# A change to a kernel

A Trainium2 kernel in raw Bass. Each change is traced through the code before it is run; then its result is given, and at the end why.

## The inputs

From the reference program:

~~~python
kernel_name = 'mk_adj_preln_d2_adj_256_422be1'
~~~

The reference program's inputs, by name, type and shape:

~~~text
x: float32 [64, 256, 256]
adj: float32 [64, 256, 256]
L0_gnn_W: float32 [256, 256]
L0_gnn_b: float32 [256]
L1_gnn_w_se: float32 [3, 256]
L1_gnn_b_se: float32 [3]
L1_gnn_conv1_w: float32 [256, 256, 1]
L1_gnn_bn1_g: float32 [256]
L1_gnn_bn1_b: float32 [256]
L1_gnn_bn1_m: float32 [256]
L1_gnn_bn1_v: float32 [256]
L1_gnn_conv2_w: float32 [256, 256, 17]
L1_gnn_bn2_g: float32 [256]
L1_gnn_bn2_b: float32 [256]
L1_gnn_bn2_m: float32 [256]
L1_gnn_bn2_v: float32 [256]
L1_gnn_w_msg: float32 [256, 256]
L1_gnn_b_msg: float32 [256]
L1_gnn_w_ih: float32 [768, 512]
L1_gnn_b_ih: float32 [768]
L1_gnn_w_hh: float32 [768, 256]
L1_gnn_b_hh: float32 [768]
~~~

## The kernel

This version passes the check below. Parts that the changes do not touch are left out, as marked.

~~~python
import math
from contextlib import ExitStack
import numpy as np
import concourse.bass as bass
from concourse import mybir
F32 = mybir.dt.float32
F32R = mybir.dt.float32r
ACT = mybir.ActivationFunctionType
ALU = mybir.AluOpType
AX_X = mybir.AxisListType.X
NT = 80
NF = NT // 2
TILE = 64
EPS = 1e-5
TINY = 1e-30
def bins():
    return [(0, False), (NF, False)] + [(f, im) for f in range(1, NF) for im in (False, True)]
def spectrum_rows(s, inverse=False):
    out = []
    for f, im in bins():
        v = -np.sin(2 * np.pi * f * s / NT) if im else np.cos(2 * np.pi * f * s / NT)
        out.append(v * ((1.0 if f in (0, NF) else 2.0) / NT) if inverse else v)
    return np.stack(out, axis=1)
def dft_table():
    out = np.zeros((2 * TILE, 2 * NT))
    for j in range(2):
        out[j * TILE:j * TILE + TILE, j * NT:j * NT + NT] = spectrum_rows(np.arange(TILE))
    return out.astype(np.float32)
REACHED = ((0, 72), (0, 136), (56, 200), (120, 256), (184, 256))
GT_COLUMNS = sum(end - first for first, end in REACHED)
def idft_table():
    g = np.zeros((4 * NT, 4 * TILE + 16))
    for j in range(4):
        g[j * NT:j * NT + NT, j * TILE:j * TILE + NT] = spectrum_rows(np.arange(NT) - 8, True).T
    out = np.concatenate([g[64 * q:64 * q + 64, first + 8:end + 8] for q, (first, end) in enumerate(REACHED)], axis=1)
    return np.concatenate([out, out]).astype(np.float32)
def tap_table():
    k = np.arange(17) - 8
    out = np.zeros((7, 17, 4, 20, 7))
    for r, (f, im) in enumerate(bins()):
        re, imag = np.cos(2 * np.pi * k * f / NT), np.sin(2 * np.pi * k * f / NT)
        v = re if f in (0, NF) else imag - re if im else -imag - re
        for o in range(7):
            out[o, :, r // 20, r % 20, o] = v
    return out.reshape(119, 560).astype(np.float32)
class Place:
    def __init__(self, nc, at):
        self.nc, self.at = nc, at
    def __call__(self, name, shape, dt=F32):
        t = self.nc.alloc_sbuf_tensor_at(name, shape, dt, offset=self.at)
        self.at += -(-4 * math.prod(shape[1:]) // 32) * 32
        return t
    def hl(self, name, shape):
        return [self(f"{name}{h}", shape, F32R) for h in "hl"]
class Engine:
    def __init__(self, e):
        self.e, self.past = e, {}
    def wait_ge(self, sem, v):
        if v > self.past.get(sem.name, 0):
            self.past[sem.name] = v
            self.e.wait_ge(sem, v)
def mm3(lhs, rhs, o, first, last, pairs):
    n = 3 * len(pairs)
    i = 0
    for l, r in pairs:
        for a, c in ((0, 0), (0, 1), (1, 0)):
            yield lhs[a][l], rhs[c][r], o, first and i == 0, last and i == n - 1
            i += 1
def multiply(e, steps):
    for l, r, o, start, stop in steps:
        done = e.matmul(o, l, r, start=start, stop=stop, skip_group_check=True)
    return done
NAMES = """
half one ident_in col_in eye2_in w0_in b0_in tt_in w1_in se_in bm_in ft_in gt_in tap0 tap1 s2w s2t
consts crs diag rows normrow w1s chi clo ones taps
ldx0 ldx1 lda0 lda1 lat0 lat1 st0 ag0a ag0 deg0 degm rs0 dd sd sbias hd ah agg aghi aglo
out0 u x2 sx20 sx21 st1 ag1a ag1 rs1 n1b xn xnt xt sxt xxhi xxlo s uvf uvh uv cm0 cm1 tcm0 tcm1 h1 mshi mslo
dist af am axhi axlo nmp nm snm dft0 dft1 xe0 xe1 sxa0 sxa1 sxb0 sxb1
unit wev wevd lxh0 lxh1 xsum xhi xlo wsum wpart whi0 whi wlo frq com mt ye sy0 sy1 sy2 sy3
lwg0 lwg1 lwg2 lwg3 lwg4 lwg5 wghi wg ly0 ly1 ly2 lxn0 lxn1 lnm0 lnm1 nmhi nmlov nmlop xnhi xnlov xnlop
idf xct xchi xclo ghn gr gin gz gn tr v w nn tz dl e oo lx20 lx21 ot osb so0 so1
""".split()
def gnn_kernel(nc, x, adj, adjt, w0t, w1mt, wset, wgt, w2r, bc, cols, ftab, gtab, ttab, eye, out):
    NB = x.shape[0]
    NP, NG = NB // 2, NB // 4
    NW = -(-256 // 7)
    UNITS = 2 * -(-NW // 3)
    x_v = x.rearrange("b (t p) c -> b p t c", p=128)
    adj_v = adj.rearrange("b (t p) m -> b p t m", p=128)
    adjt_v = adjt.rearrange("b (t p) m -> b p t m", p=128)
    blocked = "(p n) (j i) (h q k) -> p h q i n j k"
    out_v = out.rearrange(blocked, n=2, i=32, h=2, k=32)
    x2_d = nc.dram_tensor("x2_d", (NB, 256, 256), F32, kind="Internal").ap()
    xh_d = nc.dram_tensor("xh_d", (128, 2, NF // 2, NG, 64), F32, kind="Internal").ap()
    xn_d = nc.dram_tensor("xn_d", (NP, 128, 2, 2, 256), F32, kind="Internal").ap()
    x2_v = x2_d.rearrange(blocked, n=2, i=32, h=2, k=32)
    y_d = nc.dram_tensor("y_d", (NB, 4 * NT, 256), F32, kind="Internal").ap()
    s2_d = nc.dram_tensor("s2_d", (256,), F32, kind="Internal").ap()
    nm_d = nc.dram_tensor("nm_d", (NB, 128, 512), F32, kind="Internal").ap()
    with ExitStack() as ctx:
        S = {n: ctx.enter_context(nc.semaphore(n)) for n in NAMES}
        P = [ctx.enter_context(nc.psum_tensor(f"P{i}", [128, 512], F32)) for i in range(8)]
        keep = Place(nc, -(-nc.sbuf_base // 64) * 64)
        ident = keep("ident", [128, 128])
        col = keep("col", [128, 32])
        cold = keep("cold", [128, 24])
        gt = keep("gt", [128, GT_COLUMNS])
        bse, low_u, low_v = col[:, 28:29], col[:, 29:30], col[:, 30:31]
        b2, hrz, hn_b, n_b = cold[:, 6:8], cold[:, 8:12], cold[:, 12:14], col[:, 20:22]
        tt_w = keep("tt_w", [119, 560])
        third = Place(nc, keep.at)
        taps = keep("taps", [119, NW, 256])
        wg = third.hl("wg", [128, 6, 768])
# ... lines 114 to 119 left out
        p1, p2, p3 = Place(nc, keep.at), Place(nc, keep.at), Place(nc, keep.at)
        ft = p1("ft", [128, 2 * NT])
        hd = [p1(f"hd{i}", [128, 2, 256]) for i in range(2)]
        ah = [p1(f"ah{i}", [128, 512]) for i in range(2)]
        w0 = p1.hl("w0", [128, 2, 256])
        w1m = p1.hl("w1m", [128, 2, 512])
        wse = p1.hl("wse", [128, 2, 128])
        b0 = p1("b0", [128, 256])
        b1m = p1("b1m", [128, 512])
        half = p1("half", [128, 4])
        guard = p1("guard", [128, 4])
        s2t = p1("s2t", [119, NW])
        sm = [p1(f"sm{i}", [128, 64]) for i in range(7)]
        ag = p1.hl("ag", [128, 512])
        xn = p1("xn", [128, 2, 256])
        xt = p1("xt", [128, 512])
        xx = p1.hl("xx", [128, 512])
        p1.at = spectra_at = keep.at + 40960
        xs = [p1(f"x{i}", [128, 2, 256]) for i in range(5)]
        a_ = [p1(f"a{i}", [128, 2, 256]) for i in range(2)]
        eye2 = p1("eye2", [128, 512])
        at = [p1(f"at{i}", [128, 512]) for i in range(7)]
        x2 = [p1(f"x2{i}", [128, 2, 256]) for i in range(2)]
        uvf = p1("uvf", [128, 2, 256])
        stage = Place(nc, p1.at)
        st_w0 = stage("st_w0", [128, 2, 256])
        st_w1 = stage("st_w1", [128, 2, 512])
        st_se = stage("st_se", [128, 2, 128])
        ones = stage("ones", [128, 128])
        diag = stage("diag", [128, 4, 128])
        s1r = stage("s1r", [128, 256])
        ms = p1.hl("ms", [128, 2, 256])
        ax = p1.hl("ax", [128, 512])
        nm = p1("nm", [128, 512])
        uvh = p1("uvh", [128, 2, 256], F32R)
        uv = p1("uv", [128, 2, 256], F32R)
        tcm = p1("tcm", [128, 2, 512])
        h1 = [p1(f"h1{i}", [128, 2, 256]) for i in range(2)]
        af = p1("af", [128, 512])
        xst = [p1(f"xst{i}", [128, 2, NT, 16]) for i in range(2)]
        wf.append(p2("wf1", [128, 20, 2, 256]))
        assert p2.at == spectra_at
        xl = [p2(f"xl{i}", [128, 32, 64]) for i in range(2)]
        xh = [p2.hl(f"xh{i}", [128, 2, 2, 256]) for i in range(3)]
        wh = [p2.hl(f"wh{i}", [128, 2, 2, 256]) for i in range(3)]
        xsum = [p2(f"xsum{i}", [128, 2, 256]) for i in range(3)]
        wsum = [p2(f"wsum{i}", [128, 2, 256]) for i in range(3)]
        mt = [p2(f"mt{i}", [128, 256]) for i in range(2)]
        yo = [p2(f"yo{i}", [128, 512]) for i in range(4)]
        xnx.append(p3.hl("xnx1", [128, 2, 512]))
        yt = [p3(f"yt{i}", [128, 5, 128]) for i in range(3)]
        nmx = [p3.hl(f"nmx{i}", [128, 2, 512]) for i in range(2)]
        xct = [p3(f"xct{i}", [128, 2, 256]) for i in range(2)]
        xcx = [p3.hl(f"xcx{i}", [128, 2, 2, 256]) for i in range(2)]
        oo = [p3(f"oo{i}", [128, 2, 2, 256]) for i in range(2)]
        tr = p3("tr", [128, 512])
        tz = p3("tz", [128, 512])
        gn = p3("gn", [128, 512])
        nn = p3("nn", [128, 512])
        ot = p3("ot", [128, 2, 256])
        x2l = [p3(f"x2l{i}", [128, 2, 2, 256]) for i in range(2)]
        DFT, OUT0, NMP, DIST, AG, SXN, CM1, CM0 = range(8)
        TURNS = NB + 11
        def loaded(b, ring):
            return 16 * (b // ring + 1)
        def parts(b):
            return min(7, 256 - 7 * b)
        def live(i, lag, n=NB):
            return 0 <= i - lag < n
        def load_x(e, b):
            e.wait_ge(S["st0"], b - 1)
            e.wait_ge(S["x2"], b - 4)
            e.e.dma_start(xs[b % 5][:, :, :], x_v[b]).then_inc(S[f"ldx{b % 2}"], 16)
        def load_adj(e, b):
            e.wait_ge(S["deg0"], b - 1)
            e.e.dma_start(a_[b % 2][:, :, :], adj_v[b]).then_inc(S[f"lda{b % 2}"], 16)
        def load_adjt(e, b):
            e.wait_ge(S["ah"], b - 1)
            e.wait_ge(S["am"], b - 6)
            e.e.dma_start(at[b % 7][:, :].rearrange("p (t m) -> p t m", t=2), adjt_v[b]).then_inc(
                S[f"lat{b % 2}"], 16)
        def store_spectra(e, k):
            g, c, r = k // 4, k % 2, k % 4 // 2
            e.wait_ge(S[f"xe{c}"], 4 * g + 4)
            e.e.dma_start(xh_d[:, c, r * NF // 4:(r + 1) * NF // 4, g, :],
                          xst[g % 2][:, c, r * NF:(r + 1) * NF, :].rearrange("p (q s) t -> p q (s t)", s=4)).then_inc(
                              S[f"sx{'ab'[r]}{g % 2}"], 16)
        def first_sync(e, i):
            if live(i, 0):
                if i + 1 < NB:
                    load_x(e, i + 1)
                    load_adj(e, i + 1)
                load_adjt(e, i)
            if live(i, 11, NB - 4):
                store_spectra(e, i - 11)
            if NB + 7 <= i < NB + 9:
                for n in range(2):
                    store_spectra(e, NB - 4 + 2 * (i - NB - 7) + n)
            if live(i, 8):
                b = i - 8
                e.wait_ge(S["nm"], b + 1)
                e.e.dma_start(nm_d[b], nm[:, :]).then_inc(S["snm"], 16)
            if live(i, 4):
                b = i - 4
                e.wait_ge(S["x2"], b + 1)
                e.e.dma_start(x2_d[b].rearrange("(t p) c -> p t c", p=128), x2[b % 2][:, :, :]).then_inc(S[f"sx2{b % 2}"], 16)
            if live(i, 5):
                b = i - 5
                e.wait_ge(S["xt"], b + 1)
                e.e.dma_start(xn_d[b // 2][:, :, b % 2, :],
                              xt[:, :].rearrange("p (c t) -> p c t", c=2)).then_inc(S["sxt"], 16)
            if live(i, 8, NW):
                j = i - 8
                n = 17 * parts(j)
                e.wait_ge(S["taps"], j - 1)
                e.e.dma_start(taps[0:n, j, :], w2r[119 * j:119 * j + n]).then_inc(S[f"tap{j % 2}"], 16)
        def spectrum_out(e, b, c):
            g, j = b // 4, b % 4
            src = P[(DFT, OUT0)[c]][:, 0:4 * NT].rearrange("p (j r) -> p r j", j=4)
            dst = xst[g % 2][:, c, :, 4 * j:4 * j + 4]
            e.wait_ge(S[f"dft{c}"], b + 1)
            for half in "ab":
                e.wait_ge(S[f"sx{half}{g % 2}"], 32 * (g // 2))
            e.e.copy(dst, src).then_inc(S[f"xe{c}"], 1)
        def relu(e, b):
            e.wait_ge(S["tcm0"], b + 1)
            e.wait_ge(S["tcm1"], b + 1)
            e.wait_ge(S["dft1"], b - 1)
            e.e.activation(h1[b % 2][:, :, :], tcm[:, :, 0:256], ACT.Relu).then_inc(S["h1"], 1)
# ... lines 249 to 325 left out
        def norm(e, m, base, done):
            st = m[:, base:base + 12].rearrange("p (t s) -> p t s", t=2)
            mv = m[:, base + 12:base + 16].rearrange("p (t s) -> p t s", t=2)
            for i in range(2):
                t = e.e.bn_aggr(mv[:, i, :], st[:, i, :])
            t.then_inc(done, 1)
        def agg_low(e, b):
            e.wait_ge(S["aghi"], b + 1)
            e.wait_ge(S["out0"], b)
            e.e.tensor_tensor(ag[1][:, :], P[AG][:, :], ag[0][:, :], ALU.subtract).then_inc(S["aglo"], 1)
# ... lines 336 to 445 left out
        def moments(e, m, base, done):
            mv = m[:, base + 12:base + 16].rearrange("p (t s) -> p s t", t=2)
            e.e.tensor_tensor(m[:, base + 16:base + 18], guard[:, 0:2], mv[:, 0, :], ALU.subtract)
            e.e.tensor_tensor(m[:, base + 18:base + 20], guard[:, 2:4], mv[:, 1, :], ALU.add).then_inc(done, 1)
        def first_gpsimd(e, i):
            if live(i, 4):
# ... lines 452 to 455 left out
                e.wait_ge(S["ag1a"], b + 1)
                e.e.tensor_tensor(m[:, 36:38], m[:, 58:60], half[:, 0:2], ALU.pow).then_inc(S["rs1"], 1)
                e.wait_ge(S["rs1"], b + 1)
                e.e.tensor_tensor(m[:, 38:40], m[:, 56:58], m[:, 36:38], ALU.mult).then_inc(S["n1b"], 1)
            if live(i, 1):
# ... lines 461 to 465 left out
                e.wait_ge(S["degm"], b + 1)
                e.e.tensor_tensor(m[:, 26:30], m[:, 18:22], half[:, 0:4], ALU.pow).then_inc(S["rs0"], 1)
                e.wait_ge(S["rs0"], b + 1)
                e.e.tensor_tensor(m[:, 30:32], m[:, 28:30], m[:, 24:26], ALU.mult).then_inc(S["dd"], 1)
                e.wait_ge(S["dd"], b + 1)
                e.e.tensor_tensor(m[:, 32:34], m[:, 26:28], m[:, 30:32], ALU.mult).then_inc(S["sd"], 1)
                e.wait_ge(S["sd"], b + 1)
                e.e.tensor_tensor(m[:, 34:36], m[:, 16:18], m[:, 32:34], ALU.mult).then_inc(S["sbias"], 1)
            if live(i, 10, NW):
                j = i - 10
                e.wait_ge(S[f"tap{j % 2}"], loaded(j, 2))
                e.wait_ge(S["s2t"], 112)
                n = 17 * parts(j)
                e.e.tensor_scalar(taps[0:n, j, :], taps[0:n, j, :], s2t[0:n, j:j + 1], None,
                                  ALU.mult).then_inc(S["taps"], 1)
            if live(i, 6):
                b = i - 6
                e.wait_ge(S["af"], b + 1)
                e.wait_ge(S[f"lat{b % 2}"], loaded(b, 2))
                e.e.tensor_tensor(af[:, :], af[:, :], at[b % 7][:, :], ALU.mult).then_inc(S["am"], 1)
                e.wait_ge(S["axhi"], b + 1)
# ... lines 487 to 576 left out
        def unit_parts(n):
            m = n % UNITS
            j = 3 * (m % (UNITS // 2))
            return m // (UNITS // 2), j, min(3, NW - j)
        ONE_BANK, EARLY = 6, 10
        UNITS_INSIDE = {NB + 3: (1,), NB + 4: (3,), NB + 5: (5,)}
        UNITS_BEHIND = {NB + 2: (0,), NB + 3: (2,), NB + 4: (4,), NB + 5: (6, 7, 8, 9)}
        def unit_bank(n):
            return AG if n < ONE_BANK else 4 + n % 4
        def units_out(e, n):
            e.wait_ge(S["wevd"], min(n, EARLY))
            e.wait_ge(S["wev"], n - EARLY)
# ... lines 589 to 623 left out
        AHEAD = 4
        def units_in(f, chunk):
            part, m = f // 10, 2 * (f % 10) + chunk
            if part == 3 or m >= 18:
                return range(0)
            first = AHEAD if part == 0 else 0
            n = UNITS - first
            first += UNITS * (part + 1)
            return range(first + n * m // 18, first + n * (m + 1) // 18)
        def load_groups(e, q, first, end):
            for c in range(2):
                e.e.dma_start(xl[q % 2][:, 16 * c + first:16 * c + end, :],
                              xh_d[:, c, q, first:end, :]).then_inc(
                                  S[f"lxh{q % 2}"], 16)
        def load_first_spectra(e):
            for name in ("x2", "hd", "deg0", "ah"):
                e.wait_ge(S[name], NB)
            e.wait_ge(S["sxa0"], 32 * (NG // 2))
            e.wait_ge(S["sxa1"], 32 * (NG // 2 - 1))
            for q in range(2):
                load_groups(e, q, 0, NG - 1)
        def load_last_spectra(e):
            e.wait_ge(S["sxa1"], 32 * (NG // 2))
            for q in range(2):
                load_groups(e, q, NG - 1, NG)
        def load_spectra(e, q):
            for name in ("sxa0", "sxa1", "sxb0", "sxb1"):
                e.wait_ge(S[name], 32 * (NG // 2))
            e.wait_ge(S["xhi"], 2 * q - 2)
            e.wait_ge(S["xlo"], 2 * q - 2)
            load_groups(e, q, 0, NG)
        def spectra_loaded(e, f):
            e.wait_ge(S[f"lxh{f // 2 % 2}"], 32 * (f // 4 + 2))
        def bin_of(f):
            return xl[f // 2 % 2][:, :, 32 * (f % 2):32 * (f % 2) + 32].rearrange("p g (q t) -> p q g t", q=2)
        def by_group(t):
            return t[:, :, :, :].rearrange("p q c (g t) -> p q (c g) t", g=16)
        def spectra_sum(e, f):
            spectra_loaded(e, f)
            e.wait_ge(S["frq"], 2 * f - 4)
            x = bin_of(f)
            e.e.tensor_tensor(xsum[f % 3][:, :, :].rearrange("p c (g t) -> p (c g) t", g=16), x[:, 0], x[:, 1],
                              ALU.add).then_inc(S["xsum"], 1)
        def spectra_hi(e, f):
            spectra_loaded(e, f)
            e.wait_ge(S["frq"], 2 * f - 4)
            e.e.copy(by_group(xh[f % 3][0]), bin_of(f)).then_inc(S["xhi"], 1)
        def spectra_lo(e, f):
            h, l = xh[f % 3]
            e.wait_ge(S["xhi"], f + 1)
            e.wait_ge(S["frq"], 2 * f - 4)
            e.e.tensor_tensor(by_group(l), bin_of(f), by_group(h), ALU.subtract).then_inc(S["xlo"], 1)
        def weights_of(f):
            return wf[f // 10 % 2][:, 2 * (f % 10):2 * (f % 10) + 2, :, :]
        IN_PSUM = 31
        def first_part(f):
            return P[6 + f % 2][:, :].rearrange("p (c o) -> p c o", c=2)
        def weights_sum(e, f):
            units_out(e, UNITS * (f // 10 + 1))
            e.wait_ge(S["wpart"], f + 1 - IN_PSUM)
            e.wait_ge(S["frq"], 2 * f - 4)
            w = weights_of(f)
            first = w[:, 0, :, :] if f < IN_PSUM else first_part(f)
            e.e.scalar_tensor_tensor(out=wsum[f % 3][:, :, :], in0=first, scalar=-1.0, in1=w[:, 1, :, :],
                                     op0=ALU.mult, op1=ALU.subtract).then_inc(S["wsum"], 1)
# ... lines 689 to 718 left out
        def main(chunk):
            return P[chunk]
        def common(chunk):
            return P[2 + chunk]
        def freq(e, f, chunk):
            n = 2 * f + chunk
            xb, wb = xh[f % 3], wh[f % 3]
            def product(o, q, k):
                return multiply(e.e, mm3([{c: x[:, q, c, 128 * chunk:128 * chunk + 128] for c in range(2)} for x in xb],
                                         [{c: w[:, k, c, :] for c in range(2)} for w in wb],
                                         o, True, True, [(0, 0), (1, 1)]))
# ... lines 730 to 742 left out
            product(main(chunk)[:, 0:256], 1 if f else 0, 0)
            product(main(chunk)[:, 256:512], 0 if f else 1, 1).then_inc(S["frq"], 1)
        def common_out(e, f, chunk):
            n = 2 * f + chunk
            e.wait_ge(S["com"], n - 1)
            e.wait_ge(S["ye"], n - 1)
            e.e.mul(mt[chunk][:, :], common(chunk)[:, 0:256], 0.5).then_inc(S["mt"], 1)
        def freq_out(e, f, chunk):
            n = 2 * f + chunk
            e.wait_ge(S["frq"], n + 1)
            e.wait_ge(S[f"sy{n % 4}"], 16 * (n // 4))
            if f == 0:
                e.e.tensor_copy(yo[n % 4][:, :], main(chunk)[:, :]).then_inc(S["ye"], 1)
                return
            e.wait_ge(S["mt"], n - 1)
            e.e.tensor_tensor(yo[n % 4][:, :].rearrange("p (q o) -> p q o", q=2),
                              main(chunk)[:, :].rearrange("p (q o) -> p q o", q=2),
                              mt[chunk][:, :].unsqueeze(1).broadcast_to((128, 2, 256)),
                              ALU.add).then_inc(S["ye"], 1)
        def freq_store(e, f, chunk):
            n = 2 * f + chunk
            e.wait_ge(S["ye"], n + 1)
            dst = y_d[32 * chunk:32 * chunk + 32].rearrange("b (j r) o -> (b j) r o", j=4)[:, 2 * f:2 * f + 2, :]
            e.e.dma_start(dst, yo[n % 4][:, :].rearrange("p (r o) -> p r o", r=2)).then_inc(S[f"sy{n % 4}"], 16)
        def load_wg(e, c):
            e.wait_ge(S["whi"], 30)
            e.wait_ge(S["wlo"], 30)
            e.e.dma_start(raw_wg[c][:, :], wgt.rearrange("(k p) n -> k p n", p=128)[c]).then_inc(S[f"lwg{c}"], 16)
        def load_y(e, b):
            e.wait_ge(S["frq"], 2 * NF)
            e.wait_ge(S["idf"], b - 2)
            for n in (b // 32, b // 32 + 2):
                e.wait_ge(S[f"sy{n}"], 16 * (2 * NF // 4))
            for o in range(2):
                e.e.dma_start(yt[b % 3][64 * o:64 * o + 64, :, :], y_d[b].rearrange("(q p) o -> p q o", p=64)[
                    :, :, 128 * o:128 * o + 128]).then_inc(S[f"ly{b % 3}"], 16)
        def load_pair(e, p):
            e.wait_ge(S["whi"], 30)
            e.wait_ge(S["wlo"], 30)
            e.wait_ge(S["dl"], 2 * (p - 1))
            e.e.dma_start(xnf[p % 2][:, :, :, :], xn_d[p]).then_inc(S[f"lxn{p % 2}"], 16)
        def load_nm(e, b):
            e.wait_ge(S["whi"], 30)
            e.wait_ge(S["wlo"], 30)
            e.wait_ge(S["nmlov"], min(b - 1, 2))
            e.wait_ge(S["nmlop"], b - 3)
            e.e.dma_start(nms[b % 2][:, :, :].rearrange("p c t -> p (c t)"), nm_d[b]).then_inc(S[f"lnm{b % 2}"], 16)
        def out_tile(p, o, q):
            return x2l[p % 2][32 * q:32 * q + 32, o, :, :].rearrange("p n (j k) -> p n j k", k=32)
        def load_x2(e, p):
            e.wait_ge(S["frq"], 2 * NF)
            e.wait_ge(S[f"so{p % 2}"], 128 * (p // 2))
            for o in range(2):
                for q in range(4):
                    e.e.dma_start(out_tile(p, o, q), x2_v[p, o, q]).then_inc(S[f"lx2{p % 2}"], 16)
        def store_out_half(e, i, quarters):
            e.wait_ge(S["osb"], 2 * NP + i)
            for q in quarters:
                e.e.dma_start(out_v[NP - 1, 1, q][:, i], out_tile(NP - 1, 1, q)[:, i]).then_inc(
                    S[f"so{(NP - 1) % 2}"], 16)
        def store_out(e, p, o, quarters):
            e.wait_ge(S["osb"], 2 * p + o + 1)
            for q in quarters:
                e.e.dma_start(out_v[p, o, q], out_tile(p, o, q)).then_inc(S[f"so{p % 2}"], 16)
        WG = (4, 5, 2, 3, 0, 1)
        def split_wg_hi(e, k):
            c = WG[k]
            e.wait_ge(S[f"lwg{c}"], 16)
            e.wait_ge(S["unit"], 4 * UNITS)
            e.e.copy(wg[0][:, c, :], raw_wg[c][:, :]).then_inc(S["wghi"], 1)
        def split_wg_lo(e, k):
            c = WG[k]
            e.wait_ge(S["wghi"], k + 1)
            e.wait_ge(S["unit"], 4 * UNITS)
            e.e.tensor_tensor(wg[1][:, c, :], raw_wg[c][:, :], wg[0][:, c, :], ALU.subtract).then_inc(S["wg"], 1)
        def split_nm_hi(e, b):
            p, n = b // 2, b % 2
            e.wait_ge(S[f"lnm{b % 2}"], loaded(b, 2))
            e.wait_ge(S["gz"], 2 * (p - 1))
            e.e.copy(nmx[p % 2][0][:, :, n * 256:n * 256 + 256], nms[b % 2][:, :, :]).then_inc(S["nmhi"], 1)
        def split_nm_lo(e, b, done):
            p, n = b // 2, b % 2
            o = [h[:, :, n * 256:n * 256 + 256] for h in nmx[p % 2]]
            e.wait_ge(S["nmhi"], b + 1)
            e.wait_ge(S["gz"], 2 * (p - 1))
            e.e.tensor_tensor(o[1], nms[b % 2][:, :, :], o[0], ALU.subtract).then_inc(done, 1)
        def split_xn_hi(e, p):
            e.wait_ge(S[f"lxn{p % 2}"], loaded(p, 2))
            e.wait_ge(S["gz"], 2 * (p - 1))
            e.e.copy(xnx[p % 2][0][:, :, :],
                     xnf[p % 2][:, :, :, :].rearrange("p c i t -> p c (i t)")).then_inc(S["xnhi"], 1)
        def split_xn_lo(e, p, done):
            o = xnx[p % 2]
            e.wait_ge(S["xnhi"], p + 1)
            e.wait_ge(S["gz"], 2 * (p - 1))
            e.e.tensor_tensor(o[1][:, :, :], xnf[p % 2][:, :, :, :].rearrange("p c i t -> p c (i t)"),
                              o[0][:, :, :], ALU.subtract).then_inc(done, 1)
        def idft_bank(b, o):
            return 4 + 2 * (b % 2) + o
        def idft(e, b):
            e.wait_ge(S[f"ly{b % 3}"], 2 * loaded(b, 3))
            e.wait_ge(S["gt_in"], 16)
            e.wait_ge(S["xct"], b - 1)
            y = yt[b % 3]
            g = 0
            for q, (first, end) in enumerate(REACHED):
                for o in range(2):
                    rows = slice(64 * o, 64 * o + 64)
                    t = e.e.matmul(P[idft_bank(b, o)][:, first:end], y[rows, q, :], gt[rows, g:g + end - first],
                                   start=q == 0, stop=q == 4, skip_group_check=True)
                g += end - first
            t.then_inc(S["idf"], 1)
        def branch_sum(e, b):
            p, n = b // 2, b % 2
            t = xct[b % 2]
            e.wait_ge(S["idf"], b + 1)
            e.wait_ge(S[f"lxn{p % 2}"], loaded(p, 2))
            e.wait_ge(S["xclo"], b - 1)
            e.wait_ge(S["xchi"], b - 1)
            for c in range(2):
                d = e.e.scalar_tensor_tensor(out=t[:, c, :], in0=P[idft_bank(b, c)][:, 0:256],
                                             scalar=b2[:, c:c + 1], in1=xnf[p % 2][:, c, n, :],
                                             op0=ALU.add, op1=ALU.add)
            d.then_inc(S["xct"], 1)
        def branch_lo(e, b):
            p, n = b // 2, b % 2
            t, o = xct[b % 2], xcx[p % 2]
            e.wait_ge(S["xchi"], b + 1)
            e.wait_ge(S["gz"], 2 * (p - 1))
            e.e.scalar_tensor_tensor(out=o[1][:, :, n, :], in0=t[:, :, :], scalar=0.0, in1=o[0][:, :, n, :],
                                     op0=ALU.max, op1=ALU.subtract).then_inc(S["xclo"], 1)
        def branch_vector(e, b):
            branch_sum(e, b)
            branch_lo(e, b)
        def branch_scalar(e, b):
            p, n = b // 2, b % 2
            e.wait_ge(S["xct"], b + 1)
            e.wait_ge(S["gz"], 2 * (p - 1))
            e.e.activation(xcx[p % 2][0][:, :, n, :], xct[b % 2][:, :, :], ACT.Relu).then_inc(S["xchi"], 1)
        HN, R, IN, Z = 0, 1, 2, 3
        LAST_Z = (Z, HN)
        def gate(e, p, o, k, n, blocks, first, last, at=0, end=512):
            xc = [h[:, :, :, :].rearrange("p c i t -> p c (i t)") for h in xcx[p % 2]]
            mov = [{**{c: xc[h][:, c, at:end] for c in range(2)},
                    **{2 + c: nmx[p % 2][h][:, c, at:end] for c in range(2)},
                    **{4 + c: xnx[p % 2][h][:, c, at:end] for c in range(2)}} for h in range(2)]
            w = [{c: h[:, c, n * 256 + o * 128:n * 256 + o * 128 + 128] for c in range(6)} for h in wg]
            return multiply(e.e, mm3(w, mov, P[k][:, 0:end - at], first, last, [(c, c) for c in blocks]))
        def gates_tensor(e, p, o, middle):
            n = 2 * p + o
            e.wait_ge(S["xnhi"], p + 1)
            e.wait_ge(S["xnlov"], 1)
            e.wait_ge(S["xnlop"], p)
            e.wait_ge(S["wg"], 2)
            e.wait_ge(S["ye"], 2 * NF - 1)
            e.wait_ge(S["gn"], n)
            if n != 1:
                gate(e, p, o, HN, 2, [4, 5], True, True).then_inc(S["ghn"], 1)
            e.wait_ge(S["ye"], 2 * NF)
            e.wait_ge(S["tr"], n)
            gate(e, p, o, R, 0, [4, 5], True, False)
            if n == 0:
                gate(e, p, o, Z, 1, [4, 5], True, False)
            e.wait_ge(S["wg"], 4)
            e.wait_ge(S["nmhi"], 2 * p + 2)
            e.wait_ge(S["nmlov"], 2)
            e.wait_ge(S["nmlop"], 2 * p)
            gate(e, p, o, R, 0, [2, 3], False, False)
            if n == 0:
# ... lines 912 to 979 left out
        def out_vector(e, p, o):
            n = 2 * p + o
            e.wait_ge(S["oo"], n + 1)
            e.wait_ge(S["osb"], n)
            e.e.transpose(ot[:, :, :], oo[p % 2][:, o, :, :]).then_inc(S["ot"], 1)
            e.wait_ge(S["ot"], n + 1)
            e.wait_ge(S[f"lx2{p % 2}"], 8 * loaded(p, 2))
            e.e.tensor_tensor(x2l[p % 2][:, o, :, :], ot[:, :, :], x2l[p % 2][:, o, :, :], ALU.add).then_inc(S["osb"], 1)
        def last_vector(e):
            p, n = NP - 1, 2 * NP - 1
            for i in range(2):
# ... lines 991 to 1002 left out
                e.wait_ge(S["ot"], n + 1 + i)
                e.wait_ge(S[f"lx2{p % 2}"], 8 * loaded(p, 2))
                e.e.tensor_tensor(x, ot[:, i, :], x, ALU.add).then_inc(S["osb"], 1)
        def first_stage_done(e):
            for name in ("nm", "nmp", "axlo", "axhi", "h1", "mslo", "cm0", "cm1", "s", "xxlo"):
                e.wait_ge(S[name], NB)
            for name in ("sx20", "sx21"):
                e.wait_ge(S[name], 16 * (NB // 2))
            for name in ("sxt", "snm"):
                e.wait_ge(S[name], 16 * NB)
            for name in ("xe0", "xe1"):
                e.wait_ge(S[name], NB)
            for name in ("sxa0", "sxa1", "sxb0"):
                e.wait_ge(S[name], 32 * (NG // 2))
        def last_spectra_stored(e):
            e.wait_ge(S["sxb1"], 32 * (NG // 2))
        block = ctx.enter_context(nc.Block())
        WG_LOADS = {30: (0,), 31: (1,), 34: (2,), 36: (3,), 38: (4, 5)}
        WG_HIGHS = {32: 0, 33: 1, 36: 2, 38: 3}
        @block.sync
        def _(sync):
            e = Engine(sync)
            load_x(e, 0)
            load_adj(e, 0)
            sync.dma_start(col[:, 0:31], cols).then_inc(S["col_in"], 16)
            load_adjt(e, 0)
            sync.dma_start(eye2[:, :], eye).then_inc(S["eye2_in"], 16)
            load_x(e, 1)
            load_adj(e, 1)
            load_adjt(e, 1)
            sync.dma_start(st_w0[:, :, :], w0t.rearrange("(k p) n -> p k n", p=128)).then_inc(S["w0_in"], 16)
            load_x(e, 2)
            load_adj(e, 2)
            sync.dma_start(ident[:, :], eye[:, 0:128]).then_inc(S["ident_in"], 16)
            sync.dma_start(b0[:, :], bc[:, 0, :]).then_inc(S["b0_in"], 16)
            first_sync(e, 2)
            sync.dma_start(st_w1[:, :, :], w1mt.rearrange("(k p) n -> p k n", p=128)).then_inc(S["w1_in"], 16)
            sync.dma_start(st_se[:, :, :], wset.rearrange("(k p) n -> p k n", p=128)).then_inc(S["se_in"], 16)
            sync.dma_start(b1m[:, 256:512], bc[:, 1, :]).then_inc(S["bm_in"], 16)
            first_sync(e, 3)
            e.wait_ge(S["consts"], 2)
            sync.dma_start(s2_d.rearrange("(h p) -> p h", p=128), cold[:, 2:4],
                           allow_slow_non_contiguous=True).then_inc(S["s2w"], 16)
            first_sync(e, 4)
            sync.dma_start(tt_w[:, :], ttab).then_inc(S["tt_in"], 16)
            first_sync(e, 5)
            sync.dma_start(ft[:, :], ftab).then_inc(S["ft_in"], 16)
            e.wait_ge(S["s2w"], 16)
            for o in range(7):
                n = NW - 1 if 7 * (NW - 1) + o >= 256 else NW
                rows = s2_d[o:7 * n + o - 6:7].unsqueeze(0).broadcast_to((17, n))
                sync.dma_start(s2t[17 * o:17 * o + 17, 0:n], rows,
                               allow_slow_non_contiguous=True).then_inc(S["s2t"], 16)
            for i in range(6, TURNS):
                first_sync(e, i)
                if i == NB + 2:
                    sync.dma_start(gt[:, :], gtab).then_inc(S["gt_in"], 16)
                if i == NB + 4:
                    load_first_spectra(e)
                if i == NB + 7:
                    load_last_spectra(e)
            first_stage_done(e)
            for f in range(NF):
                if f % 2 and (f + 3) // 2 < NF // 2:
                    load_spectra(e, (f + 3) // 2)
                for k in WG_LOADS.get(f, ()):
                    load_wg(e, WG[k])
                if f == 36:
                    load_pair(e, 0)
                if f > 37:
                    load_nm(e, f - 38)
                for chunk in range(2):
                    freq_store(e, f, chunk)
            for b in range(3):
                load_y(e, b)
            for p in range(2):
                load_x2(e, p)
            for p in range(NP):
                b = 2 * p
                if p + 1 < NP:
                    load_pair(e, p + 1)
                    load_nm(e, b + 2)
                    load_nm(e, b + 3)
                    if p == 0:
                        load_y(e, 3)
                    if b + 4 < NB:
                        load_y(e, b + 4)
                if p:
                    store_out(e, p - 1, 1, range(4))
                if p and p + 1 < NP:
                    load_x2(e, p + 1)
                store_out(e, p, 0, range(4))
                if b + 5 < NB:
                    load_y(e, b + 5)
# ... lines 1097 to 1101 left out
        def _(scalar):
            e = Engine(scalar)
            for i in range(2):
                first_scalar(e, i)
            e.wait_ge(S["w0_in"], 16)
            scalar.copy(w0[0][:, :, :], st_w0[:, :, :]).then_inc(S["chi"], 1)
            first_scalar(e, 2)
            e.wait_ge(S["ident_in"], 16)
            e.wait_ge(S["consts"], 4)
            for n, k in enumerate((0, 1, 4, 5)):
                t = scalar.activation(diag[:, n, :], ident[:, :], ACT.Copy, scale=cold[:, k:k + 1])
            t.then_inc(S["diag"], 1)
            first_scalar(e, 3)
            e.wait_ge(S["rows"], 1)
            scalar.copy(s1r[:, :], P[CM1][:, 0:256])
            scalar.copy(b1m[:, 0:256], P[CM1][:, 256:512]).then_inc(S["normrow"], 1)
            e.wait_ge(S["w1s"], 1)
            scalar.copy(w1m[0][:, :, :], st_w1[:, :, :]).then_inc(S["chi"], 1)
            e.wait_ge(S["se_in"], 16)
            scalar.copy(wse[0][:, :, :], st_se[:, :, :]).then_inc(S["chi"], 1)
            first_scalar(e, 4)
            first_scalar(e, 5)
            e.wait_ge(S["clo"], 3)
            for i in range(6, TURNS):
                first_scalar(e, i)
            for n in range(EARLY, UNITS):
                if n == UNITS - 6:
                    first_stage_done(e)
                    spectra_hi(e, 0)
                unit_out(e, n)
            for f in range(2):
                weights_hi(e, f)
# ... lines 1134 to 1174 left out
        def _(vector):
            e = Engine(vector)
            first_vector(e, 0)
            e.wait_ge(S["col_in"], 16)
            vector.tensor_scalar(cold[:, 20:24], col[:, 12:16], EPS, None, ALU.add).then_inc(S["consts"], 1)
            first_vector(e, 1)
            e.wait_ge(S["crs"], 1)
            vector.tensor_tensor(cold[:, 0:4], cold[:, 0:4], col[:, 0:4], ALU.mult).then_inc(S["consts"], 1)
            e.wait_ge(S["consts"], 2)
            vector.tensor_tensor(cold[:, 4:8], cold[:, 0:4], col[:, 8:12], ALU.mult).then_inc(S["consts"], 1)
            e.wait_ge(S["consts"], 3)
            vector.tensor_tensor(cold[:, 4:8], col[:, 4:8], cold[:, 4:8], ALU.subtract).then_inc(S["consts"], 1)
            first_vector(e, 2)
            vector.tensor_tensor(cold[:, 8:12], col[:, 16:20], col[:, 22:26], ALU.add).then_inc(S["consts"], 1)
            e.wait_ge(S["consts"], 5)
            vector.tensor_scalar(cold[:, 8:12], cold[:, 8:12], 0.5, None, ALU.mult)
            vector.tensor_scalar(cold[:, 12:14], col[:, 26:28], 0.5, None, ALU.mult)
# ... lines 1192 to 1241 left out
        def _(gpsimd):
            e = Engine(gpsimd)
            gpsimd.memset(half[:, :], -0.5)
            gpsimd.memset(guard[:, 0:2], 0.0)
            gpsimd.memset(guard[:, 2:4], EPS).then_inc(S["half"], 1)
            gpsimd.memset(ones[:, :], 1.0).then_inc(S["one"], 1)
            e.wait_ge(S["one"], 1)
            gpsimd.memset(uvf[32:64, 0, :], -0.5).then_inc(S["ones"], 1)
            e.wait_ge(S["ones"], 1)
            gpsimd.memset(uvf[64:96, 1, :], -0.5).then_inc(S["ones"], 1)
            e.wait_ge(S["half"], 1)
            e.wait_ge(S["ones"], 2)
            first_gpsimd(e, 1)
            e.wait_ge(S["consts"], 1)
            gpsimd.tensor_tensor(cold[:, 0:4], cold[:, 20:24], half[:, 0:4], ALU.pow).then_inc(S["crs"], 1)
            for i in range(2, 6):
                first_gpsimd(e, i)
# ... lines 1259 to 1275 left out
        def _(tensor):
            e = Engine(tensor)
            e.wait_ge(S["one"], 1)
            for n in range(26):
                tensor.matmul(P[CM1][:, 0:128], ones[:, :], ones[:, :], start=True, stop=True, skip_group_check=True)
            for i in range(4):
                first_tensor(e, i)
            e.wait_ge(S["diag"], 1)
            for n in range(4):
                t = tensor.matmul(P[CM1][:, n * 128:n * 128 + 128], ones[:, :], diag[:, n, :],
                                  start=True, stop=True, skip_group_check=True)
            t.then_inc(S["rows"], 1)
            first_tensor(e, 4)
            e.wait_ge(S["normrow"], 1)
            for i in range(5, TURNS):
                first_tensor(e, i)
            for n in range(EARLY, UNITS + AHEAD):
                filter_unit(e, n)
            for name in ("xe0", "xe1", "nm", "af"):
                e.wait_ge(S[name], NB)
            for f in range(NF):
                for chunk in range(2):
                    freq(e, f, chunk)
                    for n in units_in(f, chunk):
# ... lines 1300 to 1308 left out
def kernel(**inputs):
# ... lines 1310 to 1312 left out
    rows = lambda v: np.broadcast_to(v[None, :], (128, 256))
# ... lines 1314 to 1316 left out
        for k, half in enumerate(halves):
# ... lines 1318 to 1322 left out
    arrays = {
# ... lines 1324 to 1330 left out
        "w2r": a["L1_gnn_conv2_w"].transpose(0, 2, 1).reshape(256 * 17, 256),
        "bc": np.stack([rows(a[n]) for n in (
            "L0_gnn_b", "L1_gnn_b_msg")], axis=1),
        "cols": np.concatenate([by_part(a[n]) for n in (
            "L1_gnn_bn1_g", "L1_gnn_bn2_g", "L1_gnn_bn1_b", "L1_gnn_bn2_b", "L1_gnn_bn1_m", "L1_gnn_bn2_m",
            "L1_gnn_bn1_v", "L1_gnn_bn2_v", "L1_gnn_b_ih", "L1_gnn_b_hh")] + [bse], axis=1),
        "ftab": dft_table(),
        "gtab": idft_table(),
        "ttab": tap_table(),
        "eye": np.eye(256, dtype=np.float32).reshape(2, 128, 256).transpose(1, 0, 2).reshape(128, 512),
    }
    arrays = {f"in_{k}": np.ascontiguousarray(v) for k, v in arrays.items()}
    nc = bacc.Bacc("TRN2", target_bir_lowering=False, num_devices=1, dynamic_dma_scratch_size=8192)
    args = [nc.dram_tensor(n, v.shape, mybir.dt.from_np(v.dtype), kind="ExternalInput").ap()
            for n, v in arrays.items()]
    out = nc.dram_tensor("out", a["x"].shape, F32, kind="ExternalOutput").ap()
    gnn_kernel(nc, *args, out)
    r = run_bass_kernel_spmd(nc, [arrays], core_ids=[0])
    return r.results[0]["out"]
~~~

## The check

Each version is built for the chip and then run in the instruction-level simulator with its race detector on. The run must end, and the outputs must be finite and agree with the reference within bounds. A version can fail by a data race, a semaphore race, a deadlock, NaN or inf, wrong values, a read of memory that it has not written, or a refusal by the build. The simulator fills memory that was never written with NaN and refuses most reads of bytes that still belong to an earlier tile.

## Change 1, to the kernel above

~~~diff
--- before.py
+++ after.py
@@ -43,6 +43,11 @@
         for o in range(7):
             out[o, :, r // 20, r % 20, o] = v
     return out.reshape(119, 560).astype(np.float32)
+def channel_tables():
+    c = np.arange(256)
+    rows = (np.arange(119)[None, :] // 17 == (c % 7)[:, None]).astype(np.float32)
+    turns = (np.arange(-(-256 // 7))[None, :] == (c // 7)[:, None]).astype(np.float32)
+    return np.concatenate([t[h:h + 128] for h in (0, 128) for t in (rows, turns)], axis=1)
 class Place:
     def __init__(self, nc, at):
         self.nc, self.at = nc, at
@@ -71,16 +76,16 @@
         done = e.matmul(o, l, r, start=start, stop=stop, skip_group_check=True)
     return done
 NAMES = """
-half one ident_in col_in eye2_in w0_in b0_in tt_in w1_in se_in bm_in ft_in gt_in tap0 tap1 s2w s2t
+half one ident_in col_in eye2_in w0_in b0_in tt_in w1_in se_in bm_in ft_in gt_in tap0 tap1 s2_in s2t
 consts crs diag rows normrow w1s chi clo ones taps
 ldx0 ldx1 lda0 lda1 lat0 lat1 st0 ag0a ag0 deg0 degm rs0 dd sd sbias hd ah agg aghi aglo
 out0 u x2 sx20 sx21 st1 ag1a ag1 rs1 n1b xn xnt xt sxt xxhi xxlo s uvf uvh uv cm0 cm1 tcm0 tcm1 h1 mshi mslo
 dist af am axhi axlo nmp nm snm dft0 dft1 xe0 xe1 sxa0 sxa1 sxb0 sxb1
 unit wev wevd lxh0 lxh1 xsum xhi xlo wsum wpart whi0 whi wlo frq com mt ye sy0 sy1 sy2 sy3
-lwg0 lwg1 lwg2 lwg3 lwg4 lwg5 wghi wg ly0 ly1 ly2 lxn0 lxn1 lnm0 lnm1 nmhi nmlov nmlop xnhi xnlov xnlop
+lwg0 lwg1 lwg2 lwg3 lwg4 lwg5 wghi wg ly0 ly1 ly2 ly3 lxn0 lxn1 lnm0 lnm1 nmhi nmlov nmlop xnhi xnlov xnlop
 idf xct xchi xclo ghn gr gin gz gn tr v w nn tz dl e oo lx20 lx21 ot osb so0 so1
 """.split()
-def gnn_kernel(nc, x, adj, adjt, w0t, w1mt, wset, wgt, w2r, bc, cols, ftab, gtab, ttab, eye, out):
+def gnn_kernel(nc, x, adj, adjt, w0t, w1mt, wset, wgt, w2r, bc, cols, ftab, gtab, ttab, s2gv, eye, out):
     NB = x.shape[0]
     NP, NG = NB // 2, NB // 4
     NW = -(-256 // 7)
@@ -95,7 +100,6 @@
     xn_d = nc.dram_tensor("xn_d", (NP, 128, 2, 2, 256), F32, kind="Internal").ap()
     x2_v = x2_d.rearrange(blocked, n=2, i=32, h=2, k=32)
     y_d = nc.dram_tensor("y_d", (NB, 4 * NT, 256), F32, kind="Internal").ap()
-    s2_d = nc.dram_tensor("s2_d", (256,), F32, kind="Internal").ap()
     nm_d = nc.dram_tensor("nm_d", (NB, 128, 512), F32, kind="Internal").ap()
     with ExitStack() as ctx:
         S = {n: ctx.enter_context(nc.semaphore(n)) for n in NAMES}
@@ -129,6 +133,7 @@
         half = p1("half", [128, 4])
         guard = p1("guard", [128, 4])
         s2t = p1("s2t", [119, NW])
+        s2g = p1("s2g", [128, 2, 119 + NW])
         sm = [p1(f"sm{i}", [128, 64]) for i in range(7)]
         ag = p1.hl("ag", [128, 512])
         xn = p1("xn", [128, 2, 256])
@@ -167,7 +172,7 @@
         mt = [p2(f"mt{i}", [128, 256]) for i in range(2)]
         yo = [p2(f"yo{i}", [128, 512]) for i in range(4)]
         xnx.append(p3.hl("xnx1", [128, 2, 512]))
-        yt = [p3(f"yt{i}", [128, 5, 128]) for i in range(3)]
+        yt = [p3(f"yt{i}", [128, 5, 128]) for i in range(4)]
         nmx = [p3.hl(f"nmx{i}", [128, 2, 512]) for i in range(2)]
         xct = [p3(f"xct{i}", [128, 2, 256]) for i in range(2)]
         xcx = [p3.hl(f"xcx{i}", [128, 2, 2, 256]) for i in range(2)]
@@ -474,7 +479,7 @@
             if live(i, 10, NW):
                 j = i - 10
                 e.wait_ge(S[f"tap{j % 2}"], loaded(j, 2))
-                e.wait_ge(S["s2t"], 112)
+                e.wait_ge(S["s2t"], 3)
                 n = 17 * parts(j)
                 e.e.tensor_scalar(taps[0:n, j, :], taps[0:n, j, :], s2t[0:n, j:j + 1], None,
                                   ALU.mult).then_inc(S["taps"], 1)
@@ -770,12 +775,12 @@
             e.e.dma_start(raw_wg[c][:, :], wgt.rearrange("(k p) n -> k p n", p=128)[c]).then_inc(S[f"lwg{c}"], 16)
         def load_y(e, b):
             e.wait_ge(S["frq"], 2 * NF)
-            e.wait_ge(S["idf"], b - 2)
+            e.wait_ge(S["idf"], b - 3)
             for n in (b // 32, b // 32 + 2):
                 e.wait_ge(S[f"sy{n}"], 16 * (2 * NF // 4))
             for o in range(2):
-                e.e.dma_start(yt[b % 3][64 * o:64 * o + 64, :, :], y_d[b].rearrange("(q p) o -> p q o", p=64)[
-                    :, :, 128 * o:128 * o + 128]).then_inc(S[f"ly{b % 3}"], 16)
+                e.e.dma_start(yt[b % 4][64 * o:64 * o + 64, :, :], y_d[b].rearrange("(q p) o -> p q o", p=64)[
+                    :, :, 128 * o:128 * o + 128]).then_inc(S[f"ly{b % 4}"], 16)
         def load_pair(e, p):
             e.wait_ge(S["whi"], 30)
             e.wait_ge(S["wlo"], 30)
@@ -840,10 +845,10 @@
         def idft_bank(b, o):
             return 4 + 2 * (b % 2) + o
         def idft(e, b):
-            e.wait_ge(S[f"ly{b % 3}"], 2 * loaded(b, 3))
+            e.wait_ge(S[f"ly{b % 4}"], 2 * loaded(b, 4))
             e.wait_ge(S["gt_in"], 16)
             e.wait_ge(S["xct"], b - 1)
-            y = yt[b % 3]
+            y = yt[b % 4]
             g = 0
             for q, (first, end) in enumerate(REACHED):
                 for o in range(2):
@@ -1040,20 +1045,13 @@
             sync.dma_start(st_se[:, :, :], wset.rearrange("(k p) n -> p k n", p=128)).then_inc(S["se_in"], 16)
             sync.dma_start(b1m[:, 256:512], bc[:, 1, :]).then_inc(S["bm_in"], 16)
             first_sync(e, 3)
-            e.wait_ge(S["consts"], 2)
-            sync.dma_start(s2_d.rearrange("(h p) -> p h", p=128), cold[:, 2:4],
-                           allow_slow_non_contiguous=True).then_inc(S["s2w"], 16)
             first_sync(e, 4)
-            sync.dma_start(tt_w[:, :], ttab).then_inc(S["tt_in"], 16)
+            sync.dma_start(s2g[:, :, :].rearrange("p h j -> p (h j)"), s2gv).then_inc(S["s2_in"], 16)
             first_sync(e, 5)
             sync.dma_start(ft[:, :], ftab).then_inc(S["ft_in"], 16)
-            e.wait_ge(S["s2w"], 16)
-            for o in range(7):
-                n = NW - 1 if 7 * (NW - 1) + o >= 256 else NW
-                rows = s2_d[o:7 * n + o - 6:7].unsqueeze(0).broadcast_to((17, n))
-                sync.dma_start(s2t[17 * o:17 * o + 17, 0:n], rows,
-                               allow_slow_non_contiguous=True).then_inc(S["s2t"], 16)
-            for i in range(6, TURNS):
+            first_sync(e, 6)
+            sync.dma_start(tt_w[:, :], ttab).then_inc(S["tt_in"], 16)
+            for i in range(7, TURNS):
                 first_sync(e, i)
                 if i == NB + 2:
                     sync.dma_start(gt[:, :], gtab).then_inc(S["gt_in"], 16)
@@ -1073,7 +1071,7 @@
                     load_nm(e, f - 38)
                 for chunk in range(2):
                     freq_store(e, f, chunk)
-            for b in range(3):
+            for b in range(4):
                 load_y(e, b)
             for p in range(2):
                 load_x2(e, p)
@@ -1083,8 +1081,6 @@
                     load_pair(e, p + 1)
                     load_nm(e, b + 2)
                     load_nm(e, b + 3)
-                    if p == 0:
-                        load_y(e, 3)
                     if b + 4 < NB:
                         load_y(e, b + 4)
                 if p:
@@ -1120,7 +1116,13 @@
             e.wait_ge(S["se_in"], 16)
             scalar.copy(wse[0][:, :, :], st_se[:, :, :]).then_inc(S["chi"], 1)
             first_scalar(e, 4)
+            e.wait_ge(S["s2_in"], 16)
+            for h in range(2):
+                t = scalar.activation(s2g[:, h, 119:119 + NW], s2g[:, h, 119:119 + NW], ACT.Copy, scale=cold[:, 2 + h:3 + h])
+            t.then_inc(S["s2t"], 1)
             first_scalar(e, 5)
+            e.wait_ge(S["s2t"], 2)
+            scalar.copy(s2t[:, :], P[NMP][0:119, 0:NW]).then_inc(S["s2t"], 1)
             e.wait_ge(S["clo"], 3)
             for i in range(6, TURNS):
                 first_scalar(e, i)
@@ -1287,6 +1289,11 @@
             t.then_inc(S["rows"], 1)
             first_tensor(e, 4)
             e.wait_ge(S["normrow"], 1)
+            e.wait_ge(S["s2t"], 1)
+            for h in range(2):
+                t = tensor.matmul(P[NMP][0:119, 0:NW], s2g[:, h, 0:119], s2g[:, h, 119:119 + NW],
+                                  start=h == 0, stop=h == 1, skip_group_check=True)
+            t.then_inc(S["s2t"], 1)
             for i in range(5, TURNS):
                 first_tensor(e, i)
             for n in range(EARLY, UNITS + AHEAD):
@@ -1337,6 +1344,7 @@
         "ftab": dft_table(),
         "gtab": idft_table(),
         "ttab": tap_table(),
+        "s2gv": channel_tables(),
         "eye": np.eye(256, dtype=np.float32).reshape(2, 128, 256).transpose(1, 0, 2).reshape(128, 512),
     }
     arrays = {f"in_{k}": np.ascontiguousarray(v) for k, v in arrays.items()}
~~~

### Trace

1. The hunks, in order.
 - `channel_tables()` is new: per half, 119 row indicators and 37 turn indicators, so [128, 312] after concatenation.
 - `NAMES`: `s2w` leaves, `s2_in` and `ly3` enter. The argument `s2gv` is added and `s2_d` removed.
 - `s2g` [128, 2, 156] is inserted in `p1` between `s2t` and `sm`. `yt` grows from 3 to 4 tiles in `p3`.
 - The taps' wait becomes `s2t >= 3`. `load_y` and `idft` use a ring of 4.
 - Sync: the `s2_d` store and the seven `s2t` loads go, an `s2g` load comes, and `tt_w` moves after turn 6. Four `load_y` calls run up front.
 - Scalar scales `s2g`, then copies `P[NMP]` into `s2t`. Tensor adds two matmuls into `P[NMP]`. The host array `s2gv` is added.

2. Semaphore total. One name leaves and two enter. The printed list holds about 150 names, under the 256 on the core, of which some are reserved. Closed.

3. Table contents. For channel c = 7j + o, `rows[c, m]` is 1 when m // 17 == c % 7, and `turns[c, j]` is 1 when j == c // 7. The product over c of rows × scaled turns gives s2[7j + o] at row m, column j. That is what the broadcast DMAs placed. For j = 36, c runs 252..255, so rows with o ≥ 4 give 0. `parts(36)` = 4 uses only 68 rows. Each sum has one nonzero term. Values close.

4. Scaling of `s2g`. Scalar waits `s2_in >= 16`, then runs `scalar.activation(s2g[:, h, 119:119 + NW], ..., scale=cold[:, 2 + h:3 + h])`. `cold[:, 2:4]` is final at `consts` = 2, and this queue waited `consts >= 4` before `diag`. In and out are the same unit-step bytes. The increment sits on the second ACTIVATE, and the Trainium skill says ScalarE's queue is strict FIFO. Closed.

5. The matmuls. Tensor waits `s2t >= 1`. lhsT is [128, 119], rhs is [128, 37], and the output is 119 partitions × 148 bytes in one bank, start on h = 0 and stop on h = 1. Both operands are F32 in SBUF at partition 0. Scalar then waits `s2t >= 2` and copies to `s2t`, reaching 3. GpSimd waits 3. The values 1, 2, 3 each have one possible incrementer, chained. No semaphore race and no cycle: scalar reaches 1 before turn 5, tensor reaches 2 before its turn 5.

6. Bank `P[NMP]`. Could the pipeline use it at the same time? Item 0 stores `nm` at turn 8, while the scalar copy stands before turn 6. Whether a tensor write of that bank can overtake it depends on waits in first_tensor, which are partly left out. No verdict rests here.

7. `tt_w` now loads after turn 6. Its readers are in filter_unit, partly left out, with `tt_in` still a single 16 increment. A surviving wait on it would cover the move. Left open.

8. Ring of 4 for `yt`. `load_y(0..3)` waits `idf >= b - 3 <= 0`. At p = 0, `load_y(4)` waits `idf >= 1`, so slot 0 has been read; `load_y(5)` waits 2. In the middle, b = 20 waits 17, which covers item 16's read. `ly{b % 4}` gets 32 per item, and `2 * loaded(b, 4)` is 32(b // 4 + 1). The call for item 3 that was dropped is replaced by `range(4)`. Closed. `p3` grows by 2560 bytes.

9. Placement of `s2g`. It takes 2 × 156 × 4 = 1248 bytes, a multiple of 32. The next absolute statement is `p1.at = spectra_at = keep.at + 40960`, which sets the cursor whatever it held. Does everything before it still fit? Offsets from `keep.at`:
 - `ft` 640 → 640; `hd` 4096 → 4736; `ah` 4096 → 8832.
 - `w0` 4096 → 12928; `w1m` 8192 → 21120; `wse` 2048 → 23168.
 - `b0` 1024 → 24192; `b1m` 2048 → 26240; `half` 32, `guard` 32 → 26304; `s2t` 148 rounded to 160 → 26464.
 - `s2g` 1248 → 27712; `sm` 7 × 256 = 1792 → 29504.
 - `ag` 4096 → 33600; `xn` 2048 → 35648; `xt` 2048 → 37696; `xx` 4096 → 41792.
 The old end is 40544, 416 bytes inside. The new end is 41792, 832 bytes past 40960.

10. Which tensors collide? `xx[1]` covers 39744..41792. `xs[0]` starts at 40960 and covers 2048 bytes. So the last 832 bytes of `xx[1]` are the first 832 bytes of `xs[0]`, columns 0..207 of its first half, in all partitions. Does a check stop the build? `assert p2.at == spectra_at` concerns `p2`, where `wf1` is 20 × 2 × 256 × 4 = 40960 bytes, so it still holds. `Place` deliberately lays `p1`, `p2` and `p3` over one another, so an overlap alone is not refused.

11. Are the two lifetimes apart? `xs[0]` holds items 0, 5, 10, and so on. `load_x(e, 5)` is issued at turn 4 after `st0 >= 4` and `x2 >= 1`. Item 5 stays needed until its `x2`, which is stored at turn 9. `xx[1]` is the low part made from `xt`; item 0's `xt` is stored at turn 5, so `xxlo` of items 0 to 3 is written around turns 5 to 9, in the middle of item 5's life. The store turn is only sync's position, but the ring's design keeps x live over that span.

12. Does any wait order them? `load_x` has only the waits on `st0` and `x2`; neither `xxlo` nor `s`, which follows reads of `xx`, is among them. At b = 10 the DMA waits `x2 >= 6` and `st0 >= 9`, while `xx[1]` for items 3 and 4 is being written or read by the product behind `s`. Both sides descend from `x2` without a link back from `xx` to sync. The `xxlo` writer and the tensor reader are in left-out lines, yet their old waits do not concern `xs`, since the bytes used to be separate. Some pairs may happen to be ordered through `st0` on one queue, but then item 5's x is overwritten and values go wrong. The DMA write against the `xx[1]` accesses is the unguarded pair.

13. Weighing. The new broadcast path, the ring of 4 and the semaphore counts close. The `s2g` insertion pushes `xx[1]` 832 bytes into `xs[0]`, certain from the byte sum. The race detector should meet unordered accesses on those bytes first; wrong values would be the later sign. The forecast is a data race in the first stage.

Verdict before the run: it fails with a data race (chance of passing: 4 in 100).

### Result

The version read memory that it had not written, or went out of bounds.

~~~text
RuntimeError: Attempt to read data for sbuf tensor x0_100 (id: 57) accessed memory that's potentially conflicting with
  - xxl_99 (line 55, 
~~~

## Trying a fix

Steps 9 and 10 found this fault: the message names a read of `x0_100` against `xxl_99`, the 832 shared bytes. The message is cut after "line 55". `s2g` in `p1` set it off; its 1248 bytes need storage outside that sequence, and `gt` stands unused until turn `NB + 2`.

~~~diff
--- before.py
+++ after.py
@@ -134,5 +134,5 @@
         guard = p1("guard", [128, 4])
         s2t = p1("s2t", [119, NW])
-        s2g = p1("s2g", [128, 2, 119 + NW])
+        s2g = gt[:, 0:2 * (119 + NW)].rearrange("p (h j) -> p h j", h=2)
         sm = [p1(f"sm{i}", [128, 64]) for i in range(7)]
         ag = p1.hl("ag", [128, 512])
~~~

Without `s2g` the `p1` run ends at 40544 again, below 40960. The view takes 312 of the 560 columns of `gt`. The later `gtab` load overwrites it, but sync has by then waited for `taps`, which follows `s2t` reaching 3, hence both matmuls. Remaining risks are the bank `P[NMP]` in left-out turns, a hidden wait cycle around turn 5, and the larger `p3`; these seem likely to hold. Chance of passing: 80 in 100.

The patched version passed the check.

The run confirms that the build and the check pass with `s2g` as a view of `gt`, though the patched version was not run on a chip. The patch cures the fault: `xx` ends 416 bytes before `xs[0]` again. It adds no wait and gives up no part of the change. The printed `taps` waits put the `gtab` load after both matmuls. The other risks that the forecast lists rest partly on left-out lines, and no separate run tested them.

## Why change 1 failed

The check as stated decides the case: most reads of bytes that belong to another tile are refused, whatever waits order the accesses. Before the change only the 416 bytes of slack kept the tensors apart, since assigning `p1.at` moves the cursor unchecked. A chip would be harmed too: by the code both names mean the same physical bytes in a running pipeline, so x or the low part of `xx` is overwritten.

The trace in hindsight. Steps 9 and 10 found the cause with the right bytes. Step 13 went wrong in naming the kind: "The race detector should meet unordered accesses on those bytes first". The refused read came instead, and it needs no missing semaphore: a read of `xs[0]` after a write of `xx[1]` is enough, even when ordered.

Step 12 claimed "without a link back from `xx` to sync". The printed `load_x` waits only on `st0` and `x2`, but what precedes those increments is partly left out, so the claim was not proved. Its picture of items 3 and 4 in flight at b = 10, and step 11's turns 5 to 9 for `xxlo`, were estimates too. Step 12 came close when it allowed that accesses could be ordered and item 5's x still overwritten, but it turned that into wrong values instead of a refused read.

To carry over. When a tensor is inserted or enlarged before a hand-set allocator cursor, add up the bytes to that cursor and check the slack. If two named tensors then share live bytes, the simulator can refuse a read even where waits order every access; where a wait is missing as well, a race may be reported instead.
